# A change to a kernel

A Trainium2 kernel in Tile for eight cores. Each change is traced through the code before it is run; then its result is given, and at the end why.

## The reference

~~~python
import numpy as np
import jax
import jax.numpy as jnp
def _softmax(x, axis=-1):
    return jax.nn.softmax(x, axis=axis)
def _gelu(x):
    return jax.nn.gelu(x, approximate=True)
def _silu(x):
    return jax.nn.silu(x)
def _sigmoid(x):
    return jax.nn.sigmoid(x)
def _layernorm(x, axis=-1, eps=1e-05):
    m = jnp.mean(x, axis=axis, keepdims=True)
    v = jnp.var(x, axis=axis, keepdims=True)
    return (x - m) / jnp.sqrt(v + eps)
def _scatter_add(tgt, idx, src, axis=0):
    return tgt.at[idx].add(src)
def _segment_sum(src, seg, n):
    return jax.ops.segment_sum(src, seg, n)
kernel_name = 'mk_adj_preln_d2_adj_r2_c84d4b'
def setup_float32(seed: int=0):
    np.random.seed(seed)
    _w = jnp.asarray
    def _rec_inputs():
        import jax
        import jax.numpy as jnp
        _gk = jax.random.key(0)
        x = -9.806e-05 + 1 * jax.random.normal(jax.random.fold_in(_gk, 1), (4096, 128), jnp.float32)
        _a = jax.random.bernoulli(jax.random.fold_in(_gk, 2), 0.00390625, (4096, 4096))
        _a = jnp.logical_or(_a, jnp.swapaxes(_a, -1, -2))
        _a = jnp.logical_or(_a, jnp.eye(4096, dtype=bool))
        _af = _a.astype(jnp.float32)
        _af = _af * jax.random.uniform(jax.random.fold_in(_gk, 3), (4096, 4096), jnp.float32, 0.05, 1)
        adj = _af
        return (x, adj)
    x, adj = _rec_inputs()
    def _L0_gnn_setup():
        import jax, jax.numpy as jnp
        import numpy as np
        def _lap_mul(A, x):
            d = 1.0 / jnp.sqrt(jnp.sum(A, axis=-1))
            return d[:, None] * (A @ (d[:, None] * x))
        key = jax.random.key(0)
        k1, k2, k3, k4, k5, k6 = jax.random.split(key, 6)
        N, D_IN, D_OUT = (2048, 128, 128)
        x = jax.random.normal(k1, (N, D_IN), dtype=jnp.float32)
        A = jax.random.uniform(k2, (N, N), dtype=jnp.float32)
        s1 = 1.0 / np.sqrt(D_IN)
        W1 = jax.random.uniform(k3, (D_IN, D_OUT), minval=-s1, maxval=s1, dtype=jnp.float32)
        b1 = jax.random.uniform(k4, (D_OUT,), minval=-s1, maxval=s1, dtype=jnp.float32)
        W2 = jax.random.uniform(k5, (D_IN, D_OUT), minval=-s1, maxval=s1, dtype=jnp.float32)
        b2 = jax.random.uniform(k6, (D_OUT,), minval=-s1, maxval=s1, dtype=jnp.float32)
        return {'x': x, 'A': A, 'W1': W1, 'b1': b1, 'W2': W2, 'b2': b2, 'sigma': 1, 'k': 4}
    _L0_gnn_all = _L0_gnn_setup()
    _L0_gnn_in = {k: v for k, v in _L0_gnn_all.items() if k in ('W1', 'b1', 'W2', 'b2')}
    del _L0_gnn_all
    def _L1_gnn_setup():
        import jax, jax.numpy as jnp
        import numpy as np
        N = 8192
        F_IN = 128
        F_OUT = 128
        key = jax.random.key(0)
        k1, k2, k3, k4 = jax.random.split(key, 4)
        x = jax.random.normal(k1, (N, F_IN), dtype=jnp.float32)
        adj = jax.random.uniform(k2, (N, N), dtype=jnp.float32)
        bound = 1.0 / np.sqrt(2 * F_IN)
        W = jax.random.uniform(k3, (F_OUT, 2 * F_IN), minval=-bound, maxval=bound, dtype=jnp.float32)
        b = jax.random.uniform(k4, (F_OUT,), minval=-bound, maxval=bound, dtype=jnp.float32)
        return {'x': x, 'adj': adj, 'W': W, 'b': b}
    _L1_gnn_all = _L1_gnn_setup()
    _L1_gnn_in = {k: v for k, v in _L1_gnn_all.items() if k in ('W', 'b')}
    del _L1_gnn_all
    return {'x': x, 'adj': adj, 'L0_gnn_W1': _L0_gnn_in['W1'], 'L0_gnn_b1': _L0_gnn_in['b1'], 'L0_gnn_W2': _L0_gnn_in['W2'], 'L0_gnn_b2': _L0_gnn_in['b2'], 'L1_gnn_W': _L1_gnn_in['W'], 'L1_gnn_b': _L1_gnn_in['b']}
def reference_float32(x, adj, L0_gnn_W1, L0_gnn_b1, L0_gnn_W2, L0_gnn_b2, L1_gnn_W, L1_gnn_b):
    import jax
    import jax.numpy as jnp
    def _L0_gnn_ref(x, A, W1, b1, W2, b2, sigma, k):
        import jax, jax.numpy as jnp
        import numpy as np
        def _lap_mul(A, x):
            d = 1.0 / jnp.sqrt(jnp.sum(A, axis=-1))
            return d[:, None] * (A @ (d[:, None] * x))
        z = _lap_mul(A, x) @ W1 + b1
        z = jax.nn.leaky_relu(z, negative_slope=0.1)
        sq = jnp.sum(z * z, axis=-1)
        d2 = sq[:, None] + sq[None, :] - 2.0 * (z @ z.T)
        d2 = jnp.maximum(d2, 0.0)
        S = jnp.sqrt(d2 + 1e-10)
        S = jnp.exp(-S / (2.0 * sigma))
        order = jnp.argsort(-S, axis=-1)
        ranks = jnp.argsort(order, axis=-1)
        S = jnp.where(ranks < k, S, 0.0)
        A2 = S + A
        out = _lap_mul(A2, x) @ W2 + b2
        return out
    def _L1_gnn_ref(x, adj, W, b):
        import jax, jax.numpy as jnp
        import numpy as np
        N = 8192
        F_IN = 128
        F_OUT = 128
        neigh = adj @ x
        W_self = W[:, :F_IN]
        W_neigh = W[:, F_IN:]
        return x @ W_self.T + neigh @ W_neigh.T + b
    h = jnp.maximum(_layernorm(x, axis=-1), 0.0)
    x = x + _L0_gnn_ref(h, adj, L0_gnn_W1, L0_gnn_b1, L0_gnn_W2, L0_gnn_b2, 1, 4)
    h = jnp.maximum(_layernorm(x, axis=-1), 0.0)
    x = x + _L1_gnn_ref(h, adj, L1_gnn_W, L1_gnn_b)
    return x
_drawn_inputs = setup_float32
def setup_float32(seed=0):
    import zlib
    import numpy as np
    out = dict(_drawn_inputs(seed))
    spreads = {}
    factors = {'L0_gnn_W1': 5.883, 'L0_gnn_b1': 8.0, 'L1_gnn_b': 5.22}
    for name, (base, spread) in spreads.items():
        noise = np.random.default_rng([zlib.crc32(name.encode()), seed]).standard_normal(out[name].shape)
        drawn = base * np.exp(spread * noise) if base else spread * noise
        out[name] = jnp.asarray(drawn.astype(out[name].dtype))
    for name, factor in factors.items():
        out[name] = (out[name] * factor).astype(out[name].dtype)
    return out
def setup_inputs():
    return {k: jnp.asarray(v).astype(jnp.bfloat16) for k, v in setup_float32(0).items()}
def reference(**inputs):
    out = reference_float32(**{k: v.astype(jnp.float32) for k, v in inputs.items()})
    return jax.tree.map(lambda v: v.astype(jnp.bfloat16), out)
~~~

## The kernel

This version passes the check below.

~~~python
from concourse import mybir, bass
from concourse.libnrt import ArmIdentity, get_dma_mask_from_physical
bf = mybir.dt.bfloat16
f32 = mybir.dt.float32
u32 = mybir.dt.uint32
u16 = mybir.dt.uint16
i32 = mybir.dt.int32
AF = mybir.ActivationFunctionType
OP = mybir.AluOpType
AX = mybir.AxisListType
GRP = [list(range(8))]
def input_shard_spec():
    ax = ("core_a", "core_b", "hbm")
    return {"x": (ax, None), "adj": (ax, None)}
def kernel(tc, ins, outs):
    nc = tc.nc
    x, adj, W, b = ins["x"], ins["adj"], ins["L1_gnn_W"], ins["L1_gnn_b"]
    W1, b1, W2, b2 = ins["L0_gnn_W1"], ins["L0_gnn_b1"], ins["L0_gnn_W2"], ins["L0_gnn_b2"]
    out = outs[0]
    V, S_, P, E = nc.vector, nc.scalar, nc.gpsimd, nc.tensor
    nc.scalar.preload_act_table_set("natural_log_exp_and_others")
    u2d = nc.dram_tensor("u2d", [4096, 128], bf)
    with tc.sbuf_pool(name="sb", bufs=1) as sb, tc.psum_pool(name="sc", bufs=2) as psc, \
            tc.psum_pool(name="sm", bufs=2) as psm, tc.psum_pool(name="bk", bufs=1) as pbk, tc.manual_schedule():
        fl = lambda a: a[:].rearrange("p a b -> p (a b)")
        T = lambda n, s, d=bf: sb.tile(list(s), d, name=n)
        R4 = range(4)
        PS = lambda s, d=f32: psc.tile(list(s), d, name="sc", tag="sc")
        SM = lambda s, d=f32: psm.tile(list(s), d, name="sm", tag="sm")
        BK = lambda i, s, d=f32: pbk.tile(list(s), d, name=f"bk{i}", tag=f"bk{i}")
        u1a = [T(f"u1a{t}", [128, 8, 128]) for t in R4]
        zTa = [T(f"zTa{t}", [128, 8, 128]) for t in R4]
        auga = [T(f"auga{t}", [64, 8, 128]) for t in R4]
        v2all = T("v2all", [128, 4, 8, 130])
        v2a = [v2all[:, t] for t in R4]
        d2a = T("d2a", [128, 8, 2])
        ga = [T(f"ga{t}", [128, 8, 128]) for t in R4]
        x2a = [T(f"x2a{h}", [128, 8, 2, 128]) for h in range(2)]
        u2v = u2d[:, :].rearrange("(r p t) f -> r p (t f)", p=128, t=4)
        shared = [u2v] + [a[:] for a in u1a + zTa + auga + v2a + [d2a] + ga + x2a]
        with tc.collective(replica_groups=GRP, shared_outs=shared, sems=25) as cc:
            sems = list(cc.sems)
            def send(dst, src, pat):
                r = sems.pop(0)
                inc = cc.remote_dma_broadcast_einops(dst, src, remote_sem=r, repeat=pat)
                cc.wait_inc(r, inc, acquire=[dst])
            xt = T("xt", [128, 4, 128])
            S_.dma_start(out=xt[:], in_=x[:, :].rearrange("(p t) f -> p t f", t=4))
            w12 = T("w12", [128, 256])
            S_.dma_start(out=w12[:, 0:128], in_=W1[:, :])
            S_.dma_start(out=w12[:, 128:256], in_=W2[:, :])
            A = [[T(f"A{t}{hf}", [128, 2048]) for hf in range(2)] for t in R4]
            av = adj[:, :].rearrange("(p t) (h j) -> t h p j", t=4, h=2)
            scr = T("scr", [1, 16])
            def load_a(i):
                if i >= 3:
                    nc.sync.dma_start(out=scr[0:1, 2 * i:2 * i + 2], in_=A[(i - 3) // 2][(i - 3) % 2][0:1, 0:2])
                nc.sync.dma_start(out=A[i // 2][i % 2][:], in_=av[i // 2, i % 2])
            bb3 = T("bb3", [128, 3, 128])
            for i in range(8):
                load_a(i)
            for i, v in enumerate((b1, b2, b)):
                nc.sync.dma_start(out=bb3[:, i], in_=v[:].partition_broadcast(128))
            wl = T("wl", [128, 256])
            nc.sync.dma_start(out=wl[:], in_=W[:, :])
            wm = T("wm", [128, 512])
            V.memset(wm[:], 0.0)
            epsc = T("epsc", [128, 1], f32)
            V.memset(epsc[:], 1e-5)
            epsd = T("epsd", [128, 1], f32)
            V.memset(epsd[:], 1e-10)
            exq = T("exq", [128, 4], f32)
            V.memset(exq[:], -0.5)
            u2 = T("u2", [128, 4, 130])
            V.memset(u2[:, :, 128:130], 1.0)
            sg = T("sg", [128, 4, 2, 2, 32])
            V.memset(sg[:], 0.0)
            for g in range(2):
                V.memset(sg[:, :, 0, g, 3:6], 1.0)
                V.memset(sg[:, :, 1, g, 0:3], -0.5)
            ident = T("ident", [128, 128])
            P.memset(ident[:], 0.0)
            P.affine_select(out=ident[:], in_=ident[:], compare_op=OP.not_equal, fill=1.0, base=0,
                            pattern=[[-1, 128]], channel_multiplier=1)
            it4 = T("it4", [128, 128, 4], u16)
            P.iota(it4[:], pattern=[[4, 128], [0, 4]], base=0, channel_multiplier=0, allow_small_or_imprecise_dtypes=True)
            itc = T("itc", [128, 4, 8], u16)
            P.iota(itc[:], pattern=[[1, 4], [512, 8]], base=0, channel_multiplier=0, allow_small_or_imprecise_dtypes=True)
            K = [[T(f"K{h}{i}", [128, 2048], i32) for i in range(2)] for h in range(2)]
            def iota_k(h, i):
                P.iota(K[h][i][:], pattern=[[1, 2], [512, 8], [4, 128]], base=2 * h, channel_multiplier=0)
            iota_k(0, 0)
            pwm = PS([128, 2, 512])
            for i in range(9):
                E.matmul(pwm[:, i % 2], lhsT=wm[:, 0:128], rhs=wm[:], start=True, stop=True)
            hc = T("hc", [128, 4, 128])
            hT = T("hT", [128, 4, 128])
            st = T("st", [128, 4, 6], f32)
            mv = T("mv", [128, 4, 2], f32)
            lnv = T("lnv", [128, 4], f32)
            rstd = T("rstd", [128, 4], f32)
            for t in R4:
                V.bn_stats(st[:, t], xt[:, t])
            for t in R4:
                V.bn_aggr(mv[:, t], st[:, t])
            for t in R4:
                V.tensor_scalar(hc[:, t], xt[:, t], mv[:, t, 0:1], 0.0, OP.subtract, OP.max)
            S_.activation(lnv[:], mv[:, :, 1], AF.Ln, bias=epsc[:], scale=1.0)
            S_.activation(rstd[:], lnv[:], AF.Exp, scale=-0.5)
            S_.mul(lnv[:], lnv[:], -0.5)
            AT = [[T(f"AT{t}{hf}", [128, 16, 128]) for hf in range(2)] for t in R4]
            rsp = T("rsp", [128, 4, 2], f32)
            rs = T("rs", [128, 4], f32)
            lnr = T("lnr", [128, 4], f32)
            d = T("d", [128, 4], f32)
            dr = T("dr", [128, 4], f32)
            u12 = T("u12", [128, 4, 256])
            junk = T("junk", [128, 2048])
            u1s = [T(f"u1s{t}", [128, 128]) for t in R4]
            started = set()
            def unit(acc, key, src, tp, t, last=False, part=range(8)):
                for R in part:
                    E.matmul(acc, lhsT=AT[t][R // 4][:, (R % 4) * 4 + tp, :], rhs=src[tp][:, R, 0:128],
                             start=key not in started, stop=last and R == 7, skip_group_check=True)
                    started.add(key)
            def zunit(tp, t, part=range(8)):
                unit(pz[t % 2][:, t // 2], ("z", t % 2), u1a, tp, t, last=tp == 3, part=part)
            pts = {}
            def transp(t, hf):
                a4 = A[t][hf][:].rearrange("p (r q t) -> p r t q", r=4, t=4)
                if (2 * t + hf) % 3 == 2:
                    pt = [SM([128, 8, 128], bf)[:] for _ in range(2)]
                else:
                    p = PS([128, 16, 128], bf)
                    pt = [p[:, 0:8], p[:, 8:16]]
                pts[t, hf] = pt
                for c in range(16):
                    E.transpose(pt[c // 8][:, c % 8], a4[:, c // 4, c % 4], ident[:])
            def evac(t, hf, i, eng):
                eng(AT[t][hf][:, 8 * i:8 * i + 8], pts[t, hf][i])
            def rowsum(t, hf):
                V.tensor_scalar(junk[:], A[t][hf][:], 1.0, 0.0, OP.mult, OP.add, accum_out=rsp[:, t, hf:hf + 1])
            def scale_p(t):
                P.tensor_tensor(out=rs[:, t:t + 1], in0=rsp[:, t, 0:1], in1=rsp[:, t, 1:2], op=OP.add)
                P.tensor_tensor(out=d[:, t:t + 1], in0=rs[:, t:t + 1], in1=exq[:, 0:1], op=OP.pow)
                P.tensor_scalar(u1s[t][:], u12[:, t, 0:128], d[:, t:t + 1], rstd[:, t:t + 1], OP.mult, OP.mult)
                send(u1a[t][:], u1s[t][:], "R p f -> S p R f")
            ph = BK(0, [128, 4, 128], bf)
            pu = BK(1, [128, 4, 128])
            for t in R4:
                E.transpose(ph[:, t], hc[:, t], ident[:])
            S_.copy(hT[:], ph[:])
            transp(0, 0)
            rowsum(0, 0)
            evac(0, 0, 0, S_.copy)
            evac(0, 0, 1, S_.copy)
            for t in R4:
                E.matmul(pu[:, t], lhsT=hT[:, t], rhs=w12[:, 0:128], start=True, stop=True)
            rowsum(0, 1)
            V.tensor_copy(u12[:, :, 0:128], pu[:])
            transp(0, 1)
            pub = BK(0, [128, 4, 128])
            for t in R4:
                E.matmul(pub[:, t], lhsT=hT[:, t], rhs=w12[:, 128:256], start=True, stop=True)
            scale_p(0)
            evac(0, 1, 0, V.tensor_copy)
            evac(0, 1, 1, S_.copy)
            pz = [BK(1, [128, 2, 128])]
            transp(1, 0)
            rowsum(1, 0)
            evac(1, 0, 0, S_.copy)
            evac(1, 0, 1, S_.copy)
            transp(1, 1)
            rowsum(1, 1)
            scale_p(1)
            S_.copy(u12[:, :, 128:256], pub[:])
            pz.insert(0, BK(0, [128, 2, 128]))
            evac(1, 1, 0, V.tensor_copy)
            evac(1, 1, 1, S_.copy)
            transp(2, 0)
            rowsum(2, 0)
            evac(2, 0, 0, S_.copy)
            evac(2, 0, 1, S_.copy)
            zunit(0, 0)
            transp(2, 1)
            rowsum(2, 1)
            scale_p(2)
            iota_k(0, 1)
            evac(2, 1, 1, S_.copy)
            zunit(0, 1)
            transp(3, 0)
            rowsum(3, 0)
            evac(3, 0, 1, S_.copy)
            rowsum(3, 1)
            evac(2, 1, 0, V.tensor_copy)
            transp(3, 1)
            zunit(1, 0)
            zunit(1, 1)
            S_.activation(lnr[:, 3:4], rsp[:, 3, 0:1], AF.Ln, bias=rsp[:, 3, 1:2], scale=1.0)
            S_.activation(dr[:, 3:4], lnr[:, 3:4], AF.Exp, scale=-0.5, bias=lnv[:, 3:4])
            V.tensor_scalar(u1s[3][:], u12[:, 3, 0:128], dr[:, 3:4], None, OP.mult)
            send(u1a[3][:], u1s[3][:], "R p f -> S p R f")
            evac(3, 0, 0, V.tensor_copy)
            evac(3, 1, 0, V.tensor_copy)
            evac(3, 1, 1, S_.copy)
            wlT = T("wlT", [128, 2, 128])
            pw = SM([128, 2, 128], bf)
            for t in range(2):
                E.transpose(pw[:, t], wl[:, t * 128:(t + 1) * 128], ident[:])
            S_.copy(wlT[:], pw[:])
            S_.activation(d[:, 3:4], lnr[:, 3:4], AF.Exp, scale=-0.5)
            P.tensor_tensor(out=rs[:, 3:4], in0=rsp[:, 3, 0:1], in1=rsp[:, 3, 1:2], op=OP.add)
            for t in R4:
                P.tensor_scalar(u2[:, t, 0:128], u12[:, t, 128:256], rstd[:, t:t + 1], None, OP.mult)
            for tp, t in ((2, 0), (2, 1)):
                zunit(tp, t)
            b1f = T("b1f", [128, 128], f32)
            V.tensor_copy(b1f[:], bb3[:, 0])
            zTs = [T(f"zTs{t}", [128, 128]) for t in R4]
            aq = [T(f"aq{t}", [64, 2, 128]) for t in R4]
            zz = [T(f"z{t}", [128, 128]) for t in R4]
            q3 = [T(f"q3{t}", [128, 3], f32) for t in R4]
            yy = [T(f"y{t}", [128, 128], f32) for t in R4]
            def post_y(t):
                y = yy[t]
                V.scalar_tensor_tensor(out=y[:], in0=pz[t % 2][:, t // 2], scalar=d[:, t:t + 1], in1=b1f[:], op0=OP.mult, op1=OP.add)
            def post_z(t):
                y = yy[t]
                V.scalar_tensor_tensor(out=zz[t][:], in0=y[:], scalar=0.1, in1=y[:], op0=OP.mult, op1=OP.max)
            def post_b(t, sq=True):
                zj = T(f"zj{t}", [128, 128], f32)
                if sq:
                    S_.activation(zj[:], zz[t][:], AF.Square, scale=1.0 + 2.0 ** -23, accum_out=q3[t][:, 0:1])
                else:
                    V.scalar_tensor_tensor(out=zj[:], in0=zz[t][:], scalar=1.0 + 2.0 ** -22, in1=zz[t][:], op0=OP.mult, op1=OP.mult,
                                           accum_out=q3[t][:, 0:1])
                    post_c(t, V)
            def post_bt(t):
                pzt = SM([128, 128], bf)
                E.transpose(pzt[:], zz[t][:], ident[:])
                S_.copy(zTs[t][:], pzt[:])
            def send_z(t):
                send(zTa[t][:], zTs[t][:], "R p f -> S p R f")
            def post_c(t, eng):
                q = q3[t]
                qh = q[:].bitcast(bf).rearrange("p (k two) -> p k two", two=2)[:, :, 1]
                for i in range(2):
                    eng.tensor_tensor(out=q[:, i + 1:i + 2], in0=q[:, i:i + 1], in1=qh[:, i:i + 1], op=OP.subtract)
                q2 = qh.unsqueeze(1).to_broadcast([128, 2, 3])
                eng.tensor_copy(sg[:, t, 0, :, 0:3], q2)
                eng.tensor_scalar(sg[:, t, 1, :, 3:6], q2, -0.5, None, OP.mult)
            def post_d(t):
                pa = SM([64, 2, 128], bf)
                for i in range(2):
                    E.transpose(pa[:, i], sg[:, t, i].rearrange("p a b -> p (a b)"), ident[:])
                S_.copy(aq[t][:], pa[:])
                send(auga[t][:], aq[t][:, 0], "R p f -> S p R f")
            quads = [(tp, h) for tp in R4 for h in range(2)]
            def quad():
                tp, h = quads.pop(0)
                zunit(tp, 3, range(4 * h, 4 * h + 4))
            zunit(3, 0)
            post_y(0)
            post_z(0)
            zunit(3, 1)
            post_y(1)
            zunit(0, 2, range(4))
            post_b(0)
            post_bt(0)
            send_z(0)
            post_c(0, V)
            post_z(1)
            zunit(0, 2, range(4, 8))
            zunit(1, 2)
            post_d(0)
            post_b(1)
            post_bt(1)
            send_z(1)
            zunit(2, 2)
            post_c(1, V)
            m16 = T("m16", [128, 4, 5, 8], f32)
            m8 = T("m8", [128, 4, 8], f32)
            S = T("S", [128, 4, 4], f32)
            ssum = T("ssum", [128, 4], f32)
            d2 = T("d2", [128, 4], f32)
            idx = T("idx", [128, 4, 4], u32)
            G = [T(f"G{t}", [128, 4, 128]) for t in R4]
            v2s = [T(f"v2s{t}", [128, 130]) for t in R4]
            mvv = m8[:].rearrange("p t k -> p (t k)").bitcast(bf).rearrange("p (t k two) -> p t k two", t=4, two=2)
            muv = m8[:].rearrange("p t k -> p (t k)").bitcast(u16).rearrange("p (t k two) -> p t k two", t=4, two=2)
            pm = None
            def mains(tp, t):
                ps = PS([128, 2, 512])
                for q in range(2):
                    E.matmul(ps[:, q], lhsT=zTs[t][:], rhs=zTa[tp][:, 4 * q:4 * q + 4], start=True, stop=False, skip_group_check=True)
                return ps
            def scores(tp, t, ps=None, mid=None):
                kv = K[tp // 2][t % 2][:].bitcast(bf).rearrange("p (j two) -> p j two", two=2)
                ps = ps or mains(tp, t)
                for g in range(2):
                    E.matmul(ps[:, g], lhsT=aq[t][32 * g:32 * g + 32, 1], rhs=auga[tp][32 * g:32 * g + 32, 4 * g:4 * g + 4],
                             start=False, stop=True, skip_group_check=True, tile_position=(32 * g, 0))
                if mid:
                    mid()
                o = tp % 2 * 1024
                n = 512 if tp == t == 0 else 1024
                pf = ps[:].rearrange("p a b -> p (a b)")
                for i in range(0, 1024, n):
                    S_.activation(kv[:, o + i:o + i + n, 1], pf[:, i:i + n], AF.Copy)
            def topk(t, a, n, slot):
                kb = K[int(a // 2)][t % 2][:].bitcast(f32)
                o = int(a % 2 * 1024)
                V.max(out=m16[:, t, slot], in_=kb[:, o:o + int(n * 1024)])
            def merge_a(t):
                V.max(out=m8[:, t], in_=m16[:, t, 0:(5, 4, 4, 4)[t]].rearrange("p a b -> p (a b)"))
            def merge_b(t):
                V.tensor_scalar(S[:, t], mvv[:, t, 0:4, 1], -2.0, 0.0, OP.mult, OP.max)
                V.tensor_copy(idx[:, t], muv[:, t, 0:4, 0])
                V.tensor_scalar(jc[:, t], muv[:, t, 0:4, 0], 3 + 512 * 7, None, OP.bitwise_and)
            def mask(eng, t0, n):
                c = slice(4 * t0, 4 * (t0 + n))
                eng.tensor_tensor(out=msk[:, 4 * t0:4 * (t0 + n)],
                                  in0=itc[:].rearrange("p a b -> p (a b)").unsqueeze(1).to_broadcast([128, 4 * n, 32]),
                                  in1=fl(jc)[:, 4 * t0:4 * (t0 + n)].unsqueeze(2).to_broadcast([128, 4 * n, 32]), op=OP.is_equal)
                eng.tensor_tensor(out=mskS[:, c], in0=msk[:, c], in1=fl(S)[:, c].unsqueeze(2).to_broadcast([128, 4 * n, 32]), op=OP.mult)
            lnd = T("lnd", [128, 1], f32)
            d2b = T("d2b", [128, 2])
            def chain_s(t0, n):
                sv = fl(S)[:, 4 * t0:4 * (t0 + n)]
                S_.activation(sv, sv, AF.Ln, bias=epsd[:], scale=1.0)
                S_.activation(sv, sv, AF.Exp, scale=0.5)
            def chain_0():
                chain_s(0, 1)
                S_.activation(S[:, 0], S[:, 0], AF.Exp, scale=-0.5, accum_out=ssum[:, 0:1])
                S_.activation(d2[:, 0:1], ssum[:, 0:1], AF.Ln, bias=rs[:, 0:1], scale=1.0)
                S_.activation(d2[:, 0:1], d2[:, 0:1], AF.Exp, scale=-0.5)
            def chain_a():
                chain_s(1, 2)
                sv = fl(S)[:, 4:12]
                S_.activation(sv, sv, AF.Exp, scale=-0.5)
            def chain_r():
                V.tensor_reduce(out=ssum[:, 1:3], in_=S[:, 1:3], axis=AX.X, op=OP.add)
                V.tensor_tensor(out=ssum[:, 1:3], in0=ssum[:, 1:3], in1=rs[:, 1:3], op=OP.add)
            def chain_b():
                S_.activation(d2[:, 1:3], ssum[:, 1:3], AF.Ln)
                S_.activation(d2[:, 1:3], d2[:, 1:3], AF.Exp, scale=-0.5)
            def chain_3():
                S_.activation(S[:, 3], S[:, 3], AF.Ln, bias=epsd[:], scale=1.0)
                S_.activation(S[:, 3], S[:, 3], AF.Exp, scale=0.5)
                S_.activation(S[:, 3], S[:, 3], AF.Exp, scale=-0.5, accum_out=ssum[:, 3:4])
                S_.activation(lnd[:], ssum[:, 3:4], AF.Ln, bias=rs[:, 3:4], scale=1.0)
                S_.activation(d2b[:], lnd[:].to_broadcast([128, 2]), AF.Exp, scale=-0.5)
                send(d2a[:], d2b[:], "R p f -> S p R f")
                S_.activation(d2[:, 3:4], lnd[:], AF.Exp, scale=-0.5)
            def gath(t, ks):
                for k in ks:
                    P.indirect_dma_start(out=G[t][:, k], out_offset=None, in_=u2d[:, :],
                                         in_offset=bass.IndirectOffsetOnAxis(ap=idx[:, t, k:k + 1], axis=0))
            bank, col = (0, 1, 0, 1), (0, 0, 1, 1)
            def munit(tp, t):
                unit(pm[bank[t]][:, col[t]], ("m", bank[t]), v2a, tp, t)
            def vmul(t):
                V.tensor_scalar(v2s[t][:], u2[:, t], d2[:, t:t + 1], None, OP.mult)
                send(v2a[t][:], v2s[t][:], "R p f -> S p R f")
            def vsend(t):
                S_.mul(v2s[t][:], u2[:, t], d2[:, t:t + 1])
                send(v2a[t][:], v2s[t][:], "R p f -> S p R f")
            jp = T("jp", [128, 4, 4], u16)
            mskS = T("mskS", [128, 16, 32], f32)
            jc = T("jc", [128, 4, 4], u16)
            msk = T("msk", [128, 16, 32], u16)
            OH = [T(f"OH{t}", [128, 128, 4]) for t in R4]
            OHT = [T(f"OHT{t}", [128, 4, 128]) for t in R4]
            def onehot(t):
                V.tensor_scalar(jp[:, t], muv[:, t, 0:4, 0], 508, None, OP.bitwise_and)
                V.tensor_tensor(out=OH[t][:], in0=it4[:], in1=jp[:, t].unsqueeze(1).to_broadcast([128, 128, 4]), op=OP.is_equal)
            def oht(t, eng):
                po = SM([128, 4, 128], bf)
                for k in R4:
                    E.transpose(po[:, k], OH[t][:, :, k], ident[:])
                eng(OHT[t][:], po[:])
            def warm(n):
                for _ in range(n):
                    E.matmul(wps[:], lhsT=wm[:, 0:128], rhs=wm[:], start=True, stop=True)
            def warm2(n):
                w = SM([128, 512])
                for _ in range(n):
                    E.matmul(w[:], lhsT=wm[:, 0:128], rhs=wm[:], start=True, stop=True)
            p00 = mains(0, 0)
            post_d(1)
            send(u2v, u2[:, :, 0:128], "R p t f -> S R p (t f)")
            scores(0, 0, p00)
            iota_k(1, 0)
            scores(0, 1)
            topk(0, 0, .5, 0)
            topk(0, .5, .5, 1)
            zunit(3, 2)
            post_y(2)
            post_z(2)
            topk(1, 0, 1, 0)
            post_b(2)
            post_c(2, P)
            scores(1, 0)
            topk(0, 1, 1, 2)
            def mid2():
                post_bt(2)
                send_z(2)
            scores(1, 1, mid=mid2)
            topk(1, 1, 1, 1)
            quad()
            post_d(2)
            iota_k(1, 1)
            scores(0, 2)
            quad()
            topk(2, 0, 1, 0)
            scores(1, 2)
            quad()
            quad()
            scores(2, 0)
            topk(2, 1, 1, 1)
            for _ in range(4):
                quad()
            post_y(3)
            post_z(3)
            post_b(3, False)
            def mid3():
                post_bt(3)
                send_z(3)
            scores(2, 1, mid=mid3)
            xb2 = T("xb2", [128, 4, 128], f32)
            P.tensor_tensor(out=xb2[:], in0=xt[:], in1=bb3[:, 1].unsqueeze(1).to_broadcast([128, 4, 128]), op=OP.add)
            xn2 = T("xn2", [128, 4, 128], f32)
            P.tensor_scalar(xn2[:], xb2[:], -1.0, None, OP.mult)
            d2n = T("d2n", [128, 4], f32)
            wps = BK(1, [128, 512])
            topk(0, 2, 1, 3)
            scores(2, 2, mid=lambda: post_d(3))
            topk(1, 2, 1, 2)
            warm(2)
            scores(3, 0)
            topk(2, 2, 1, 2)
            scores(3, 1)
            topk(0, 3, 1, 4)
            merge_a(0)
            scores(3, 2)
            topk(1, 3, 1, 3)
            merge_b(0)
            gath(0, R4)
            merge_a(1)
            scores(0, 3)
            chain_0()
            topk(2, 3, 1, 3)
            merge_b(1)
            gath(1, R4)
            merge_a(2)
            merge_b(2)
            vmul(0)
            chain_a()
            scores(1, 3)
            topk(3, 0, 1, 0)
            chain_r()
            topk(3, 1, 1, 1)
            chain_b()
            scores(2, 3)
            vsend(1)
            vsend(2)
            mask(P, 0, 3)
            gath(2, R4)
            warm(4)
            scores(3, 3)
            pm = [BK(i, [128, 2, 128]) for i in range(2)]
            topk(3, 2, 1, 2)
            onehot(0)
            topk(3, 3, 1, 3)
            munit(0, 0)
            munit(0, 1)
            munit(0, 2)
            oht(0, S_.copy)
            munit(0, 3)
            merge_a(3)
            merge_b(3)
            chain_3()
            gath(3, R4)
            for t in range(1, 4):
                onehot(t)
            vmul(3)
            V.tensor_scalar(d2n[:], d2[:], -1.0, None, OP.mult)
            dm = T("dm", [128, 4, 4, 32], f32)
            wt = T("wt", [128, 16], f32)
            dg = [T(f"dg{t}", [128, 4, 128]) for t in R4]
            pl = {}
            def lookup(t):
                pl[t] = PS([128, 4, 32])
                for k in R4:
                    E.matmul(pl[t][:, k, 0:24].rearrange("p (a b) -> p a b", a=3), lhsT=OHT[t][:, k], rhs=v2all[:, 0:3, :, 128],
                             start=k == 0, stop=False, skip_group_check=True)
                for k in R4:
                    E.matmul(pl[t][:, k, 24:32], lhsT=OHT[t][:, k], rhs=d2a[:, :, 0], start=False, stop=k == 3, skip_group_check=True)
            def weight(t):
                V.tensor_tensor(out=dm[:, t], in0=pl[t][:], in1=mskS[:, 4 * t:4 * t + 4], op=OP.mult)
                V.tensor_reduce(out=wt[:, 4 * t:4 * t + 4], in_=dm[:, t], axis=AX.X, op=OP.add)
            def diag(t):
                for k in R4:
                    w = wt[:, t * 4 + k:t * 4 + k + 1]
                    if k >= 2 and not t:
                        S_.mul(dg[t][:, k], ident[:], w)
                    else:
                        V.tensor_scalar(dg[t][:, k], ident[:], w, None, OP.mult)
            def smm(t):
                for k in R4:
                    E.matmul(pm[bank[t]][:, col[t]], lhsT=dg[t][:, k], rhs=G[t][:, k], start=False, stop=k == 3, skip_group_check=True)
            for t in R4:
                munit(1, t)
            oht(1, S_.copy)
            munit(2, 0)
            oht(2, S_.copy)
            munit(2, 1)
            lookup(0)
            weight(0)
            diag(0)
            lookup(1)
            oht(3, S_.copy)
            weight(1)
            munit(2, 2)
            munit(3, 0)
            smm(0)
            diag(1)
            lookup(2)
            weight(2)
            munit(2, 3)
            lookup(3)
            x1 = T("x1", [128, 4, 128], f32)
            xbb = T("xbb", [128, 4, 128], f32)
            h2 = T("h2", [128, 4, 128])
            s = T("s", [128, 4, 128], f32)
            hT2 = T("hT2", [128, 4, 128])
            g = [T(f"g{t}", [128, 128]) for t in R4]
            st2 = T("st2", [128, 4, 6], f32)
            mv2 = T("mv2", [128, 4, 2], f32)
            r2 = T("r2", [128, 4], f32)
            def sterm(t):
                V.scalar_tensor_tensor(out=s[:, t], in0=ptu[:, t % 2, t // 2, 0:128], scalar=r2[:, t:t + 1], in1=xbb[:, t], op0=OP.mult, op1=OP.add)
            def ln_x(t):
                V.scalar_tensor_tensor(out=x1[:, t], in0=pm[bank[t]][:, col[t]], scalar=d2n[:, t:t + 1], in1=xn2[:, t], op0=OP.mult, op1=OP.add)
            def ln_v(t):
                ln_x(t)
                V.bn_stats(st2[:, t], x1[:, t])
                V.bn_aggr(mv2[:, t], st2[:, t])
            def ln_s(t):
                S_.activation(h2[:, t], x1[:, t], AF.Relu, bias=mv2[:, t, 0:1], scale=-1.0)
                S_.activation(r2[:, t:t + 1], mv2[:, t, 1:2], AF.Ln, bias=epsc[:], scale=1.0)
                S_.activation(r2[:, t:t + 1], r2[:, t:t + 1], AF.Exp, scale=-0.5)
            def ln_p(t):
                pht = SM([128, 128], bf)
                E.transpose(pht[:], h2[:, t], ident[:])
                S_.copy(hT2[:, t], pht[:])
            def ln_b(t):
                pt = ptu[:, t % 2, t // 2]
                E.matmul(pt, lhsT=hT2[:, t], rhs=fl(wlT), start=t < 2, stop=True, skip_group_check=True)
                S_.mul(g[t][:], pt[:, 128:256], r2[:, t:t + 1])
                send(ga[t][:], g[t][:], "R p f -> S p R f")
            def gunit(tp, t):
                unit(po[:, t % 2, t // 2 * 128:t // 2 * 128 + 128], ("o", t % 2), ga, tp, t, last=tp == 3)
            ln_v(0)
            mask(V, 3, 1)
            weight(3)
            ln_s(0)
            munit(3, 1)
            smm(1)
            diag(2)
            ln_v(1)
            ln_p(0)
            munit(3, 2)
            ptu = PS([128, 2, 2, 256])
            po = PS([128, 2, 512])
            ln_b(0)
            ln_s(1)
            smm(2)
            ln_v(2)
            diag(3)
            ln_p(1)
            munit(3, 3)
            ln_b(1)
            ln_s(2)
            gunit(0, 0)
            ln_p(2)
            smm(3)
            ln_v(3)
            gunit(0, 1)
            ln_b(2)
            ln_s(3)
            gunit(0, 2)
            gunit(0, 3)
            ln_p(3)
            gunit(1, 0)
            ln_b(3)
            for t in range(1, 4):
                gunit(1, t)
            for t in R4:
                V.tensor_tensor(out=xbb[:, t], in0=bb3[:, 2], in1=x1[:, t], op=OP.subtract)
            for t in R4:
                sterm(t)
            for tp, t in ((2, 0), (2, 1)):
                gunit(tp, t)
            ov = out[:, :].rearrange("(r p h t) f -> h p r (t f)", p=128, h=2, t=2)
            x2 = T("x2", [128, 4, 128])
            for t in R4:
                for tp in ((3,) if t < 2 else (2, 3)):
                    gunit(tp, t)
                V.tensor_tensor(out=x2[:, t], in0=po[:, t % 2, t // 2 * 128:t // 2 * 128 + 128], in1=s[:, t], op=OP.add)
                V.tensor_copy(x2a[t // 2][:, 0, t % 2], x2[:, t])
            xs = [sems.pop(0) for _ in range(3)]
            xd = [lambda r: x2a[0][:, r], lambda r: x2a[1][:, r, 0], lambda r: x2a[1][:, r, 1]]
            xsrc = [x2[:, 0:2], x2[:, 2], x2[:, 3]]
            for arm in tc.SwitchCoreId([mybir.EngineType.Pool, mybir.EngineType.SP]):
                base = int(arm) // 8 * 8
                chip = {a.logical % 8: a for a in (ArmIdentity(base + k, n=512) for k in range(8))}
                root, rank = chip[0], arm.logical % 8
                masks = [get_dma_mask_from_physical(int(chip[r]) % 128, int(root) % 128) for r in range(8)]
                if rank:
                    for i in range(3):
                        cc.remote_dma(xd[i](rank), xsrc[i], remote_sem=xs[i], pid=root.pa.pnc, routing_id=root.pa.rid,
                                      dma_engine_mask=masks[rank])
                else:
                    inc = sum(bin(m).count("1") for m in masks[1:])
                    for i in range(3):
                        cc.wait_inc(xs[i], inc, acquire=[x2a[0][:, 1:8] if i == 0 else x2a[1][:, 1:8, i - 1]])
                    for h in range(2):
                        nc.sync.dma_start(out=ov[h], in_=x2a[h][:].rearrange("p r t f -> p r (t f)"))
~~~

## The check

Each version is built for the chip and then run in the instruction-level simulator with its race detector on. The run must end, and the outputs must be finite and agree with the reference within bounds. A version can fail by a data race, a semaphore race, a deadlock, NaN or inf, wrong values, a read of memory that it has not written, or a refusal by the build. The simulator fills memory that was never written with NaN and refuses most reads of bytes that still belong to an earlier tile. Tile gives a tile its slot at its first write; tiles of one tag take their slots in the order in which the code first writes them, while other ready work may be reordered; a deadlock over slots is found when the kernel is built.

## Change 1, to the kernel above

~~~diff
--- before.py
+++ after.py
@@ -317,12 +317,9 @@
                 V.tensor_scalar(S[:, t], mvv[:, t, 0:4, 1], -2.0, 0.0, OP.mult, OP.max)
                 V.tensor_copy(idx[:, t], muv[:, t, 0:4, 0])
                 V.tensor_scalar(jc[:, t], muv[:, t, 0:4, 0], 3 + 512 * 7, None, OP.bitwise_and)
-            def mask(eng, t0, n):
-                c = slice(4 * t0, 4 * (t0 + n))
-                eng.tensor_tensor(out=msk[:, 4 * t0:4 * (t0 + n)],
-                                  in0=itc[:].rearrange("p a b -> p (a b)").unsqueeze(1).to_broadcast([128, 4 * n, 32]),
-                                  in1=fl(jc)[:, 4 * t0:4 * (t0 + n)].unsqueeze(2).to_broadcast([128, 4 * n, 32]), op=OP.is_equal)
-                eng.tensor_tensor(out=mskS[:, c], in0=msk[:, c], in1=fl(S)[:, c].unsqueeze(2).to_broadcast([128, 4 * n, 32]), op=OP.mult)
+            def mask():
+                V.tensor_tensor(out=msk[:], in0=itc[:].rearrange("p a b -> p (a b)").unsqueeze(1).to_broadcast([128, 16, 32]),
+                                in1=fl(jc).unsqueeze(2).to_broadcast([128, 16, 32]), op=OP.is_equal)
             lnd = T("lnd", [128, 1], f32)
             d2b = T("d2b", [128, 2])
             def chain_s(t0, n):
@@ -366,7 +363,6 @@
                 S_.mul(v2s[t][:], u2[:, t], d2[:, t:t + 1])
                 send(v2a[t][:], v2s[t][:], "R p f -> S p R f")
             jp = T("jp", [128, 4, 4], u16)
-            mskS = T("mskS", [128, 16, 32], f32)
             jc = T("jc", [128, 4, 4], u16)
             msk = T("msk", [128, 16, 32], u16)
             OH = [T(f"OH{t}", [128, 128, 4]) for t in R4]
@@ -464,7 +460,6 @@
             scores(2, 3)
             vsend(1)
             vsend(2)
-            mask(P, 0, 3)
             gath(2, R4)
             warm(4)
             scores(3, 3)
@@ -475,16 +470,17 @@
             munit(0, 0)
             munit(0, 1)
             munit(0, 2)
+            munit(0, 3)
             oht(0, S_.copy)
-            munit(0, 3)
             merge_a(3)
             merge_b(3)
             chain_3()
             gath(3, R4)
-            for t in range(1, 4):
-                onehot(t)
+            onehot(1)
+            onehot(2)
+            mask()
             vmul(3)
-            V.tensor_scalar(d2n[:], d2[:], -1.0, None, OP.mult)
+            onehot(3)
             dm = T("dm", [128, 4, 4, 32], f32)
             wt = T("wt", [128, 16], f32)
             dg = [T(f"dg{t}", [128, 4, 128]) for t in R4]
@@ -497,7 +493,7 @@
                 for k in R4:
                     E.matmul(pl[t][:, k, 24:32], lhsT=OHT[t][:, k], rhs=d2a[:, :, 0], start=False, stop=k == 3, skip_group_check=True)
             def weight(t):
-                V.tensor_tensor(out=dm[:, t], in0=pl[t][:], in1=mskS[:, 4 * t:4 * t + 4], op=OP.mult)
+                V.tensor_tensor(out=dm[:, t], in0=pl[t][:], in1=msk[:, 4 * t:4 * t + 4], op=OP.mult)
                 V.tensor_reduce(out=wt[:, 4 * t:4 * t + 4], in_=dm[:, t], axis=AX.X, op=OP.add)
             def diag(t):
                 for k in R4:
@@ -505,7 +501,7 @@
                     if k >= 2 and not t:
                         S_.mul(dg[t][:, k], ident[:], w)
                     else:
-                        V.tensor_scalar(dg[t][:, k], ident[:], w, None, OP.mult)
+                        V.tensor_scalar(dg[t][:, k], ident[:], w, S[:, t, k:k + 1] if t else None, OP.mult, *([OP.mult] if t else []))
             def smm(t):
                 for k in R4:
                     E.matmul(pm[bank[t]][:, col[t]], lhsT=dg[t][:, k], rhs=G[t][:, k], start=False, stop=k == 3, skip_group_check=True)
@@ -514,10 +510,11 @@
             oht(1, S_.copy)
             munit(2, 0)
             oht(2, S_.copy)
-            munit(2, 1)
             lookup(0)
             weight(0)
+            V.tensor_tensor(out=wt[:, 0:4], in0=wt[:, 0:4], in1=S[:, 0], op=OP.mult)
             diag(0)
+            munit(2, 1)
             lookup(1)
             oht(3, S_.copy)
             weight(1)
@@ -525,9 +522,11 @@
             munit(3, 0)
             smm(0)
             diag(1)
+            V.tensor_scalar(d2n[:], d2[:], -1.0, None, OP.mult)
             lookup(2)
-            weight(2)
             munit(2, 3)
+            munit(3, 1)
+            smm(1)
             lookup(3)
             x1 = T("x1", [128, 4, 128], f32)
             xbb = T("xbb", [128, 4, 128], f32)
@@ -562,26 +561,26 @@
             def gunit(tp, t):
                 unit(po[:, t % 2, t // 2 * 128:t // 2 * 128 + 128], ("o", t % 2), ga, tp, t, last=tp == 3)
             ln_v(0)
-            mask(V, 3, 1)
+            ln_s(0)
+            ln_v(1)
+            weight(2)
+            diag(2)
             weight(3)
-            ln_s(0)
-            munit(3, 1)
-            smm(1)
-            diag(2)
-            ln_v(1)
-            ln_p(0)
-            munit(3, 2)
             ptu = PS([128, 2, 2, 256])
             po = PS([128, 2, 512])
+            munit(3, 2)
+            ln_p(0)
+            munit(3, 3)
             ln_b(0)
             ln_s(1)
             smm(2)
             ln_v(2)
             diag(3)
             ln_p(1)
-            munit(3, 3)
             ln_b(1)
             ln_s(2)
+            gunit(0, 0)
+            ln_p(2)
             gunit(0, 0)
             ln_p(2)
             smm(3)
~~~

### Trace

1. The diff, in order.
- `mask` becomes one V `tensor_tensor` over `msk[128,16,32]`; the multiply by `S` goes.
- `mskS` is removed (128×16×32 f32).
- `mask(P, 0, 3)` leaves the Pool queue.
- `munit(0, 3)` moves before `oht(0)`; `onehot(1..3)` is interleaved with `mask()` and `vmul(3)`; `d2n` moves later.
- `weight` multiplies `pl[t]` (PSUM, tag sc) by `msk`.
- `diag` takes `S[:, t, k:k+1]` as a second scalar when t is not 0; for t=0, `wt[:, 0:4]` is multiplied by `S[:, 0]`.
- `munit(2, 1)` moves after `diag(0)`.
- `munit(3, 1)` and `smm(1)` move before `lookup(3)`; `weight(2)` moves after `ln_v(1)`.
- The tail is reordered around `ptu` and `po` (tag sc), and the lines `gunit(0, 0)` and `ln_p(2)` are added above the lines of the same text that remain as context.

2. Mask. Does `mask()` read `jc` before it is written? `merge_b(t)` writes `jc[:, t]` for t = 0, 1, 2 and, on the same V queue, for t = 3 before `chain_3()`; `mask()` follows `onehot(2)`. All 16 columns have a writer. `itc` flattened is 32 long, and `fl(jc)` is [128,16] broadcast to 32, so the shapes agree at [128,16,32]. `is_equal` into u16 is what the old first instruction did. No read of unwritten bytes here.

3. Does moving S out of the mask keep the weight? Formerly dm = pl·(msk·S), summed over 32 columns with one nonzero mask entry: d2[j]·S. Now wt = d2[j], and the diagonal is `ident`·wt·S. For t=1..3 the call becomes `tensor_scalar(dg, ident, w, S[:, t, k:k+1], OP.mult, OP.mult)`. Both pointer scalars are f32; the Trainium skill's Vector engine page requires two [P, 1] scalars of one instruction to share a dtype, and they do. For t=0 the call passes None and a single op, while `wt[:, 0:4]` was already multiplied by `S[:, 0]`. S is applied exactly once for each t.

4. Is S final at those reads? S[:,0] is finished by `chain_0`, S[:,1:3] by `chain_a`, S[:,3] by the third `activation` of `chain_3`. All are written earlier in the code than `diag`, and Tile adds the ACT-to-V waits from the tile accesses. `weight` has one PSUM input (`pl`) and one SBUF input (`msk`, u16), so the one-PSUM-input limit holds. Closed.

5. `d2n` now follows `diag(1)`. Its readers are `ln_x`, first in `ln_v(0)` further down the V queue; its source d2[:,3] comes from `chain_3`. `vmul(3)` after `mask()` still follows `chain_3`. The numbers and order of `send` calls stay: d2a, v2a[3], ga[0..3], so `sems` pops the same indices.

6. Slots of tag sc, two buffers. First writes run pl[0], pl[1], pl[2], pl[3], ptu, po. pl[2] needs `weight(0)`, issued before. pl[3] needs `weight(1)`, issued before. ptu, first written in `ln_b(0)`, needs `weight(2)`; po, first written in `gunit(0, 0)`, needs `weight(3)`. Can PE block what V needs? V runs `ln_v(0)`, `ln_v(1)`, `weight(2)`, `diag(2)`, `weight(3)`. `ln_v(1)` needs `smm(1)`, which PE issues before `lookup(3)`; `weight(3)` needs `lookup(3)`, which needs only pl[1] free. On PE, `munit(3, 2)`, `ln_p(0)` and `munit(3, 3)` come between, needing v2a[3] and h2[:,0], neither held by ptu. No cycle.

7. Does `munit(3, 1)` before `lookup(3)` wait on a peer that waits back? It needs v2a[3] from all cores; each core sends it in `vmul(3)`, whose scalar `d2[:, 3:4]` comes from `chain_3` before any of these matmuls. `munit(3, 0)` already needs the same tile. Closed.

8. Accumulation in pm. Tile t uses bank t%2, column t//2. For t=1 the units tp = 0, 1, 2, 3 precede `smm(1)`; for t=2, `munit(3, 2)` precedes `smm(2)`; for t=3, `munit(3, 3)` precedes `smm(3)`. Each (tp, t) occurs once: tp 0 all four early, tp 1 in a loop, tp 2 as (2,0), (2,1), (2,2), (2,3), tp 3 as (3,0), (3,1), (3,2), (3,3). `ln_v(1)` reads bank 1 with column 1 still open; Tile's bank tracking orders that read against later PE writes, and it clears no bits.

9. The end of the last hunk. The resulting text is `ln_b(1)`, `ln_s(2)`, `gunit(0, 0)`, `ln_p(2)`, `gunit(0, 0)`, `ln_p(2)`, `smm(3)`. Is this only a move? The hunk has no minus line for either name, and its new count of 26 lines holds only with both copies. So both calls are made twice.

10. The second `ln_p(2)` takes another SM tile, transposes `h2[:, 2]` again and copies the same values to `hT2[:, 2]`. Harmless repetition.

11. `gunit(0, 0)` runs `unit(po[:, 0, 0:128], ("o", 0), ga, 0, 0)`. First call, R=0: key absent, start=True, overwrite; R=1..7 accumulate. Second call, R=0: the key is in `started`, so start=False; R=0..7 all accumulate into the same columns. By the Trainium skill's PSUM page a matmul without the first flag adds where the bit is set, and it is set from the first call. po[:,0,0:128] therefore holds 2·A·ga for source tile 0. Does a later start reset it? `gunit(0, 2)` shares the key ("o", 0) and also uses start=False, so nothing clears it. The remaining units (1,0), (2,0), (3,0) add their parts once.

12. Does the excess reach the output? `x2[:, 0]` = po[:, 0, 0:128] + `s[:, 0]`, then x2a and `ov`. The excess is the neighbour term from 1024 of 4096 nodes. With about 32 neighbours a row, weights near 0.5, ReLU-normalised features near 0.4 and W_neigh up to 1/16, the neighbour term is of order 2 to 3, so a quarter of it is near 0.6 over every element of tile 0's rows: a quarter of the output. That is far past bf16 rounding. All values stay finite.

13. Weighing: slots, semaphores, operands and the S factoring hold. The doubled `gunit(0, 0)` is certain on every schedule and raises no error before the comparison. The forecast is finite but wrong output.

Verdict before the run: it gives wrong values (chance of passing: 4 in 100).

### Result

The version gave wrong values.

~~~text
AssertionError: relative error 1.481240e-01 > 2e-2
assert 0.14812400864871755 < 0.02
~~~

## Trying a fix

Steps 9 and 11 found it: the doubled `gunit(0, 0)` adds its term twice into po[:, 0, 0:128], likely giving the relative error 0.148 against 2e-2. The repair must leave one `gunit(0, 0)`; the repeated `ln_p(2)` of step 10 goes with it.

~~~diff
--- before.py
+++ after.py
@@ -582,6 +582,4 @@
             gunit(0, 0)
             ln_p(2)
-            gunit(0, 0)
-            ln_p(2)
             smm(3)
             ln_v(3)
~~~

With one call left, each of the sixteen pairs of `gunit` adds its term once, and `hT2[:, 2]` is written once. The SM tag loses one tile, which frees slots and adds no wait. The remaining risk is a second fault under the first, in the moved `S` factor, the single `mask()` or the sc slots. The trace's steps 2 to 8 hold for these when recounted, so a pass is expected. Chance of passing: 94 in 100.

The patched version passed the check.

The pass confirms that one `gunit(0, 0)` gives values within the bound and that the moved `S` factor, single `mask()` and new order hold in the simulator; the patched version was not run on a chip. Deleting the repeated lines cures the fault, adds no order and gives up nothing of the change. Removing the repeated `ln_p(2)` was not tested alone. No other place needs the same mend.

## Why change 1 failed

The rule that decides the case comes from the code's `started` set and the Trainium skill's PSUM page: only the first matmul of a key has start=True, and a matmul without the first flag adds where the bit is set. Before the change, each pair of `gunit` was called exactly once, so nothing was added twice. A chip would give wrong values too.

The trace in hindsight. The forecast was right. Step 9 found the doubled lines and step 11 decided the case by following `started`. Recounted, the last hunk has 17 context lines, 9 added and 9 removed, so 26 on each side, as step 9 uses. Step 11's single start over two calls and step 12's 1024 of 4096 nodes, about 32 neighbours and bound 1/16 also hold. Step 12's size, "near 0.6", is an estimate, which the message does not confirm. The patched version's pass bears out steps 2 to 8. It does not test step 10 alone, but by the code the repeated `ln_p(2)` only writes the same values again.

To carry over. When a reordering diff adds calls next to context lines of the same text, read the resulting sequence and count each accumulating call: a second `gunit` for one pair adds its whole product again, because only the first matmul of the bank's key has start=True, and a matmul without the first flag adds where the bit is set.
